# A change to a kernel

A Trainium2 kernel in raw Bass for eight cores. Each change is traced through the code before it is run; then its result is given, and at the end why.

## The inputs

From the reference program:

~~~python
kernel_name = 'mk_cond_resid_d1_seqx_r2_372cbf'
_drawn_inputs = setup_inputs
def setup_inputs(seed: int=0):
    np.random.seed(seed)
    _w = jnp.asarray
    def _rec_inputs():
        import jax
        import jax.numpy as jnp
        _rk = jax.random.key(seed)
        x = -0.0003929 + 0.9999 * jax.random.normal(jax.random.fold_in(_rk, 1), (128, 128, 512), jnp.float32)
        _lenS = 128 - jax.random.randint(jax.random.fold_in(_rk, 7), (128,), 0, max(1, 128 // 4) + 1, jnp.int32)
        _lenS2 = 128 - jax.random.randint(jax.random.fold_in(_rk, 8), (128,), 0, max(1, 128 // 4) + 1, jnp.int32)
        cond_1024 = 0.00782532 + 1.00527 * jax.random.normal(jax.random.fold_in(_rk, 11), (128, 512), jnp.float32)
        return (x, cond_1024)
    x, cond_1024 = _rec_inputs()
    def _L0_cond_setup():
        import jax, jax.numpy as jnp
        import numpy as np
        EPS = 1e-08
        key = jax.random.key(seed)
        ks = jax.random.split(key, 8)
        B, S, D, H = (8, 1024, 512, 512)
        scale = 1.0 / np.sqrt(D)
        return {'input_seq': jax.random.normal(ks[0], (B, S, D), dtype=jnp.float32), 'initial_hidden': jax.random.normal(ks[1], (B, H), dtype=jnp.float32), 'W_f': jax.random.normal(ks[2], (H, D), dtype=jnp.float32) * scale, 'b_f': jnp.zeros((H,), dtype=jnp.float32), 'W_i': jax.random.normal(ks[3], (H, D), dtype=jnp.float32) * scale, 'b_i': jnp.zeros((H,), dtype=jnp.float32), 'W_h': jax.random.normal(ks[4], (H, D), dtype=jnp.float32) * scale, 'b_h': jnp.zeros((H,), dtype=jnp.float32)}
    _L0_cond_all = _L0_cond_setup()
    _L0_cond_in = {k: v for k, v in _L0_cond_all.items() if k in ('W_f', 'b_f', 'W_i', 'b_i', 'W_h', 'b_h')}
    del _L0_cond_all
    return {'x': x, 'cond_1024': cond_1024, 'L0_cond_W_f': _L0_cond_in['W_f'], 'L0_cond_b_f': _L0_cond_in['b_f'], 'L0_cond_W_i': _L0_cond_in['W_i'], 'L0_cond_b_i': _L0_cond_in['b_i'], 'L0_cond_W_h': _L0_cond_in['W_h'], 'L0_cond_b_h': _L0_cond_in['b_h']}
def setup_inputs(seed=0):
    import zlib
    import numpy as np
    out = dict(_drawn_inputs(seed))
    spreads = {'L0_cond_b_f': (0.0, 2.0), 'L0_cond_b_i': (0.0, 2.0), 'L0_cond_b_h': (0.0, 2.0)}
    factors = {'L0_cond_W_f': 3.734, 'L0_cond_W_i': 3.713}
    for name, (base, spread) in spreads.items():
        noise = np.random.default_rng([zlib.crc32(name.encode()), seed]).standard_normal(out[name].shape)
        drawn = base * np.exp(spread * noise) if base else spread * noise
        out[name] = jnp.asarray(drawn.astype(out[name].dtype))
    for name, factor in factors.items():
        out[name] = (out[name] * factor).astype(out[name].dtype)
    return out
~~~

## The kernel

This version passes the check below.

~~~python
from contextlib import ExitStack
import numpy as np
import concourse.bass as bass
import concourse.mybir as mybir
from concourse.bass_utils import run_bass_kernel_spmd
P = 128
F32 = mybir.dt.float32
F32R = mybir.dt.float32r
BF16 = mybir.dt.bfloat16
ALU = mybir.AluOpType
ACT = mybir.ActivationFunctionType
CORES = 8
BATCH, TIME, DIM = 128, 128, 512
HIDDEN = 512
CORE_BATCH = BATCH // CORES
GB = 4
GROUPS = CORE_BATCH // GB
TOK = GB * TIME
KC = DIM // P
HC = HIDDEN // P
UNITS = GROUPS * HC
PAIRS = UNITS // 2
GROUP_PAIRS = HC // 2
W_CHUNKS = 3 * KC
PAD = TIME + 1
ROW = GB * PAD
BANKS = 8
X_SLOTS = 3
WEIGHT_SLOTS = 6
WARM_UPS = 12
EPS = 1e-8
FORGET, INPUT, CAND = range(3)
GATES = (FORGET, INPUT)
assert TIME == P and TOK == 512 and KC == HC == GB == 4 and DIM == HIDDEN
def build(nc, x, w_gates, w_cand, bias_in, cond_in, out):
    ctx = ExitStack()
    with ctx:
        def sb(name, shape, dt=F32):
            return ctx.enter_context(nc.sbuf_tensor(name, shape, dt))
        def sem(name):
            return ctx.enter_context(nc.semaphore(name))
        x_tile = sb("x_tile", [P, 2, KC, TOK])
        x_high = sb("x_high", [P, X_SLOTS, KC, TOK], F32R)
        x_low = sb("x_low", [P, X_SLOTS, KC, TOK], F32R)
        wg_high = sb("wg_high", [P, GROUP_PAIRS, KC, 4 * P], F32R)
        wg_low = sb("wg_low", [P, GROUP_PAIRS, KC, 4 * P], F32R)
        wc_high = sb("wc_high", [P, GROUP_PAIRS, KC, 2 * P], F32R)
        wc_low = sb("wc_low", [P, GROUP_PAIRS, KC, 2 * P], F32R)
        forget = sb("forget", [P, 2, 2, TOK])
        total = sb("total", [P, 2, 2, TOK])
        weight = sb("weight", [P, WEIGHT_SLOTS, 2, TOK])
        retain = sb("retain", [P, 2, 2, ROW])
        left = sb("left", [P, 2, ROW])
        decay = sb("decay", [P, 2, 2, ROW])
        info = sb("info", [P, 2, 2, ROW])
        start_at = sb("start_at", [P, 2, ROW])
        ones_at = sb("ones_at", [P, 2, ROW])
        keep = sb("keep", [P, 2, ROW])
        eps = sb("eps", [P, 1])
        cond = sb("cond", [P, HC, CORE_BATCH])
        bias = sb("bias", [P, 3, HC])
        logit_bank = [
            ctx.enter_context(nc.psum_tensor(f"logits{n}", [P, TOK], F32)) for n in range(BANKS)
        ]
        first_x_loaded = [sem(f"first_x_loaded{c}") for c in range(KC)]
        x_loaded = [None] + [sem(f"x_loaded{g}") for g in range(1, GROUPS)]
        w_loaded = [sem(f"w_loaded{n}") for n in range(W_CHUNKS)]
        bias_loaded = sem("bias_loaded")
        cond_loaded = sem("cond_loaded")
        out_begun = [sem(f"out_begun{g}") for g in range(GROUPS)]
        base_added = [sem(f"base_added{k}") for k in range(PAIRS)]
        info_added = [sem(f"info_added{k}") for k in range(PAIRS)]
        last_added = sem("last_added")
        consts_ready = sem("consts_ready")
        start_ready = sem("start_ready")
        x_high_ready = sem("x_high_ready")
        x_low_ready = sem("x_low_ready")
        w_high_ready = sem("w_high_ready")
        w_low_ready = sem("w_low_ready")
        logits_ready = sem("logits_ready")
        gates_ready = sem("gates_ready")
        gate_sum_ready = sem("gate_sum_ready")
        log_sum_ready = sem("log_sum_ready")
        recip_ready = sem("recip_ready")
        forget_normed = sem("forget_normed")
        input_normed = sem("input_normed")
        retain_ready = sem("retain_ready")
        decay_ready = sem("decay_ready")
        left_ready = sem("left_ready")
        weight_ready = sem("weight_ready")
        cand_gated = sem("cand_gated")
        info_summed = sem("info_summed")
        last = PAIRS - 1
        order = []
        EARLY_AT, EARLY = 4, (0, 1)
        for k in range(PAIRS):
            order += [(u, kind) for u in (2 * k, 2 * k + 1) for kind in GATES]
            if k == EARLY_AT:
                order += [(u, CAND) for j in EARLY for u in (2 * j, 2 * j + 1)]
        order += [(u, CAND) for j in range(PAIRS) if j not in EARLY for u in (2 * j, 2 * j + 1)]
        place = {tile: n for n, tile in enumerate(order)}
        def bank_of(u, kind):
            return logit_bank[place[u, kind] % BANKS]
        def group_of(u):
            return divmod(u, HC)
        def flat(t):
            return t.rearrange("p j s -> p (j s)")
        def padded(t):
            return flat(t).rearrange("p (b s) -> p b s", s=PAD)[:, :, 1:PAD]
        def plain(t):
            return flat(t).rearrange("p (b s) -> p b s", s=TIME)
        def pads(t):
            return flat(t).rearrange("p (b s) -> p b s", s=PAD)[:, :, 0:1]
        def cand_part(t, n):
            q, c = divmod(2 * n, KC)
            return t[:, q, c : c + 2, :].rearrange("p c n -> p (c n)")
        raw = [t[:, s, j, :] for t in (forget, total, weight) for s in range(2) for j in range(2)]
        W_TILES = [
            (wg_high[:, n // KC, n % KC, :], wg_low[:, n // KC, n % KC, :], raw[n]) for n in range(2 * KC)
        ] + [(cand_part(wc_high, n), cand_part(wc_low, n), raw[2 * KC + n]) for n in range(KC)]
        def w_source(n):
            return w_gates[n // KC, n % KC] if n < 2 * KC else w_cand[n - 2 * KC]
        def x_split(g):
            return KC + g
        block = ctx.enter_context(nc.Block())
        @block.sync
        def _(sp):
            for c in range(KC):
                sp.dma_start(x_tile[:, 0, c, :], x[0, :, c, :]).then_inc(first_x_loaded[c], 16)
            for n in range(KC, W_CHUNKS):
                sp.dma_start(W_TILES[n][2], w_source(n)).then_inc(w_loaded[n], 16)
                if n == KC:
                    sp.dma_start(bias[:, :, :], bias_in).then_inc(bias_loaded, 16)
            sp.dma_start(cond[:, :, :], cond_in).then_inc(cond_loaded, 16)
            sp.dma_start(x_tile[:, 1, :, :], x[1]).then_inc(x_loaded[1], 16)
            def begin_out(g):
                to = out[g].rearrange("p h (b s) -> p (h b) s", s=PAD)[:, :, 1:PAD]
                of = x[g].rearrange("p h (b s) -> p (h b) s", s=TIME)
                sp.dma_start(to, of).then_inc(out_begun[g], 16)
            begin_out(0)
            for g in range(2, GROUPS):
                sp.wait_ge(x_high_ready, x_split(g - 2))
                sp.wait_ge(x_low_ready, x_split(g - 2))
                sp.dma_start(x_tile[:, g % 2, :, :], x[g]).then_inc(x_loaded[g], 16)
                begin_out(g - 1)
            begin_out(GROUPS - 1)
            for k in range(PAIRS):
                sp.wait_ge(base_added[k], 16)
            for k in range(PAIRS - 1):
                sp.wait_ge(info_added[k], 16)
            sp.wait_ge(info_added[last], 16)
            sp.wait_ge(last_added, 16)
        @block.gpsimd
        def _(pool):
            def pad_start(k):
                g, q = divmod(k, GROUP_PAIRS)
                if k == 0:
                    pool.wait_ge(cond_loaded, 16)
                    pool.wait_ge(consts_ready, 5)
                else:
                    pool.wait_ge(decay_ready, k)
                nc.gpsimd.tensor_copy(
                    start_at[:, :, :].rearrange("p j (b s) -> p j b s", s=PAD)[:, :, :, 0],
                    cond[:, 2 * q : 2 * q + 2, g * GB : (g + 1) * GB],
                ).then_inc(start_ready, 1)
            def add_base(k):
                g, q = divmod(k, GROUP_PAIRS)
                pool.wait_ge(decay_ready, k + 1)
                pool.wait_ge(out_begun[g], 16)
                pool.dma_start(
                    out[g, :, 2 * q : 2 * q + 2, :], decay[:, k % 2, :, :], accum_op=ALU.add
                ).then_inc(base_added[k], 16)
            def add_info(k):
                g, q = divmod(k, GROUP_PAIRS)
                pool.wait_ge(info_summed, k + 1)
                pool.wait_ge(base_added[k], 16)
                pool.dma_start(
                    out[g, :, 2 * q : 2 * q + 2, :], info[:, k % 2, :, :], accum_op=ALU.add
                ).then_inc(info_added[k], 16)
            def add_last(j):
                g, q = divmod(last, GROUP_PAIRS)
                pool.wait_ge(info_summed, last + j + 1)
                pool.wait_ge(base_added[last], 16)
                pool.dma_start(
                    out[g, :, 2 * q + j, :], info[:, last % 2, j, :], accum_op=ALU.add
                ).then_inc((info_added[last], last_added)[j], 16)
            nc.gpsimd.memset(eps[:, :], EPS).then_inc(consts_ready, 1)
            nc.gpsimd.memset(keep[:, :, :], 1.0).then_inc(consts_ready, 1)
            nc.gpsimd.memset(ones_at[:, :, :], 0.0).then_inc(consts_ready, 1)
            nc.gpsimd.memset(start_at[:, :, :], 0.0).then_inc(consts_ready, 1)
            nc.gpsimd.memset(
                retain[:, :, :, :].rearrange("p k j (b s) -> p (k j b) s", s=PAD)[:, :, 0:1], 0.0
            ).then_inc(consts_ready, 1)
            nc.gpsimd.memset(
                info[:, :, :, :].rearrange("p k j (b s) -> p (k j b) s", s=PAD)[:, :, 0:1], 0.0
            ).then_inc(consts_ready, 1)
            pool.wait_ge(consts_ready, 3)
            nc.gpsimd.memset(pads(keep[:, :, :]), 0.0).then_inc(consts_ready, 1)
            nc.gpsimd.memset(pads(ones_at[:, :, :]), 1.0).then_inc(consts_ready, 1)
            for k in range(PAIRS):
                pad_start(k)
                add_base(k)
                if k == EARLY_AT:
                    for j in EARLY:
                        add_info(j)
            for k in range(len(EARLY), last):
                add_info(k)
            for j in range(2):
                add_last(j)
        @block.scalar
        def _(act):
            def split_high(c):
                act.wait_ge(first_x_loaded[c], 16)
                nc.scalar.copy(x_high[:, 0, c, :], x_tile[:, 0, c, :]).then_inc(x_high_ready, 1)
            def split_group(g):
                act.wait_ge(x_loaded[g], 16)
                if g >= X_SLOTS:
                    act.wait_ge(logits_ready, place[(g - X_SLOTS) * HC + HC - 1, CAND] + 1)
                nc.scalar.copy(
                    x_high[:, g % X_SLOTS, :, :].rearrange("p c t -> p (c t)"),
                    x_tile[:, g % 2, :, :].rearrange("p c t -> p (c t)"),
                ).then_inc(x_high_ready, 1)
            def weights_high(n):
                high, _, rows = W_TILES[n]
                act.wait_ge(w_loaded[n], 16)
                nc.scalar.copy(high, rows).then_inc(w_high_ready, 1)
            def gates(k, j):
                u = 2 * k + j
                h = u % HC
                for kind in GATES:
                    act.wait_ge(logits_ready, place[u, kind] + 1)
                    to = forget[:, k % 2, j, :] if kind == FORGET else weight[:, k % WEIGHT_SLOTS, j, :]
                    nc.scalar.activation(
                        to, bank_of(u, kind)[:, :], ACT.Sigmoid, bias=bias[:, kind, h : h + 1]
                    ).then_inc(gates_ready, 1)
            def recip(k):
                t = flat(total[:, k % 2, :, :])
                act.wait_ge(gate_sum_ready, k + 1)
                nc.scalar.activation(t, t, ACT.Ln, bias=eps[:, 0:1]).then_inc(log_sum_ready, 1)
                act.wait_ge(log_sum_ready, k + 1)
                nc.scalar.activation(t, t, ACT.Exp, scale=-1.0).then_inc(recip_ready, 1)
            def retained(k):
                act.wait_ge(forget_normed, k + 1)
                if k >= 2:
                    act.wait_ge(decay_ready, k - 1)
                    act.wait_ge(left_ready, k - 1)
                nc.scalar.activation(
                    padded(retain[:, k % 2, :, :]), plain(forget[:, k % 2, :, :]), ACT.Identity, bias=eps[:, 0:1]
                ).then_inc(retain_ready, 1)
            def load_sigmoid():
                nc.scalar.preload_act_table_set("sigmoid_and_others")
            def load_log():
                nc.scalar.preload_act_table_set("natural_log_exp_and_others")
            for n in range(KC):
                act.dma_start(W_TILES[n][2], w_source(n)).then_inc(w_loaded[n], 16)
            load_sigmoid()
            for c in range(KC):
                split_high(c)
                weights_high(c)
            for n in range(KC, W_CHUNKS):
                weights_high(n)
            act.wait_ge(bias_loaded, 16)
            act.wait_ge(consts_ready, 8)
            act.wait_ge(w_low_ready, W_CHUNKS)
            gates(0, 0)
            gates(0, 1)
            load_log()
            split_group(1)
            recip(0)
            for k in range(PAIRS - 1):
                load_sigmoid()
                if k + 1 >= WEIGHT_SLOTS:
                    act.wait_ge(cand_gated, 2 * (k + 1 - WEIGHT_SLOTS) + 2)
                gates(k + 1, 0)
                retained(k)
                gates(k + 1, 1)
                load_log()
                if k in (1, 3):
                    split_group((k + 3) // 2)
                recip(k + 1)
            retained(last)
        @block.vector
        def _(dve):
            def first_low(c):
                dve.wait_ge(x_high_ready, c + 1)
                nc.vector.tensor_tensor(
                    x_low[:, 0, c, :], x_tile[:, 0, c, :], x_high.bitcast(F32)[:, 0, c, :], ALU.subtract
                ).then_inc(x_low_ready, 1)
            def group_low(g):
                dve.wait_ge(x_high_ready, x_split(g))
                nc.vector.tensor_tensor(
                    x_low[:, g % X_SLOTS, :, :].rearrange("p c t -> p (c t)"),
                    x_tile[:, g % 2, :, :].rearrange("p c t -> p (c t)"),
                    x_high.bitcast(F32)[:, g % X_SLOTS, :, :].rearrange("p c t -> p (c t)"),
                    ALU.subtract,
                ).then_inc(x_low_ready, 1)
            def weights_low(n):
                high, low, rows = W_TILES[n]
                dve.wait_ge(w_high_ready, n + 1)
                nc.vector.tensor_tensor(low, rows, high.bitcast(F32), ALU.subtract).then_inc(w_low_ready, 1)
            def sum_gates(k):
                dve.wait_ge(gates_ready, 4 * k + 4)
                if k >= 2:
                    dve.wait_ge(input_normed, k - 1)
                nc.vector.tensor_tensor(
                    flat(total[:, k % 2, :, :]),
                    flat(forget[:, k % 2, :, :]),
                    flat(weight[:, k % WEIGHT_SLOTS, :, :]),
                    ALU.add,
                ).then_inc(gate_sum_ready, 1)
            def norm_forget(k):
                dve.wait_ge(recip_ready, k + 1)
                t = flat(forget[:, k % 2, :, :])
                nc.vector.tensor_tensor(t, t, flat(total[:, k % 2, :, :]), ALU.mult).then_inc(forget_normed, 1)
            def norm_input(k):
                dve.wait_ge(recip_ready, k + 1)
                t = flat(weight[:, k % WEIGHT_SLOTS, :, :])
                nc.vector.tensor_tensor(t, t, flat(total[:, k % 2, :, :]), ALU.mult).then_inc(input_normed, 1)
            def decay_base(k):
                dve.wait_ge(retain_ready, k + 1)
                dve.wait_ge(start_ready, k + 1)
                if k >= 2:
                    dve.wait_ge(base_added[k - 2], 16)
                nc.vector.tensor_tensor_scan(
                    flat(decay[:, k % 2, :, :]), flat(retain[:, k % 2, :, :]), flat(start_at[:, :, :]),
                    0.0, ALU.mult, ALU.add,
                ).then_inc(decay_ready, 1)
            def decay_left(k):
                dve.wait_ge(retain_ready, k + 1)
                if k >= 1:
                    dve.wait_ge(weight_ready, k)
                nc.vector.tensor_tensor_scan(
                    flat(left[:, :, :])[:, ::-1], flat(retain[:, k % 2, :, :])[:, ::-1], flat(ones_at[:, :, :])[:, ::-1],
                    1.0, ALU.mult, ALU.add,
                ).then_inc(left_ready, 1)
            def weigh(k):
                dve.wait_ge(left_ready, k + 1)
                dve.wait_ge(input_normed, k + 1)
                t = plain(weight[:, k % WEIGHT_SLOTS, :, :])
                nc.vector.tensor_tensor(t, t, padded(left[:, :, :]), ALU.mult).then_inc(weight_ready, 1)
            def gate_candidate(k, j):
                u = 2 * k + j
                dve.wait_ge(weight_ready, k + 1)
                dve.wait_ge(logits_ready, place[u, CAND] + 1)
                if k >= 2:
                    dve.wait_ge(info_added[k - 2], 16)
                nc.vector.scalar_tensor_tensor(
                    info[:, k % 2, j, :].rearrange("p (b s) -> p b s", s=PAD)[:, :, 1:PAD],
                    bank_of(u, CAND)[:, :].rearrange("p (b s) -> p b s", s=TIME),
                    bias[:, CAND, u % HC : u % HC + 1],
                    weight[:, k % WEIGHT_SLOTS, j, :].rearrange("p (b s) -> p b s", s=TIME),
                    ALU.add, ALU.mult,
                ).then_inc(cand_gated, 1)
            def sum_info(k):
                dve.wait_ge(cand_gated, 2 * k + 2)
                t = flat(info[:, k % 2, :, :])
                nc.vector.tensor_tensor_scan(
                    t, flat(keep[:, :, :]), t, 0.0, ALU.mult, ALU.add
                ).then_inc(info_summed, 1)
            def sum_last(j):
                dve.wait_ge(cand_gated, 2 * last + j + 1)
                t = info[:, last % 2, j, :]
                nc.vector.tensor_tensor_scan(
                    t, keep[:, j, :], t, 0.0, ALU.mult, ALU.add
                ).then_inc(info_summed, 1)
            def result(k):
                gate_candidate(k, 0)
                gate_candidate(k, 1)
                sum_info(k)
            for c in range(KC):
                first_low(c)
                weights_low(c)
            for n in range(KC, W_CHUNKS):
                weights_low(n)
            dve.wait_ge(consts_ready, 8)
            dve.wait_ge(bias_loaded, 16)
            sum_gates(0)
            for k in range(PAIRS - 1):
                norm_forget(k)
                norm_input(k)
                if k == 0:
                    group_low(1)
                if k == EARLY_AT:
                    for j in EARLY:
                        result(j)
                decay_base(k)
                sum_gates(k + 1)
                if k in (1, 3):
                    group_low((k + 3) // 2)
                decay_left(k)
                weigh(k)
            norm_forget(last)
            norm_input(last)
            result(2)
            decay_base(last)
            result(3)
            decay_left(last)
            weigh(last)
            for k in range(4, last):
                result(k)
            for j in range(2):
                gate_candidate(last, j)
                sum_last(j)
        @block.tensor
        def _(pe):
            def bank_freed(n):
                if n < BANKS:
                    return
                u, kind = order[n - BANKS]
                if kind == CAND:
                    pe.wait_ge(cand_gated, u + 1)
                else:
                    pe.wait_ge(gates_ready, 2 * u + kind + 1)
            def weights_of(u, kind, c):
                q, j = divmod(u % HC, 2)
                if kind == CAND:
                    cols = slice(j * P, (j + 1) * P)
                    return wc_high[:, q, c, cols], wc_low[:, q, c, cols]
                cols = slice((2 * j + kind) * P, (2 * j + kind + 1) * P)
                return wg_high[:, q, c, cols], wg_low[:, q, c, cols]
            def warm_up():
                ones = nc.const_aps.tensor(1.0, [P, TOK], BF16)
                for _ in range(WARM_UPS):
                    nc.tensor.matmul(logit_bank[BANKS - 1][:, :], ones[:, 0:P], ones, start=True, stop=True)
            def first_gates():
                tiles = order[:4]
                for c in range(KC):
                    pe.wait_ge(x_high_ready, c + 1)
                    pe.wait_ge(w_high_ready, c + 1)
                    for u, kind in tiles:
                        high, _ = weights_of(u, kind, c)
                        nc.tensor.matmul(
                            bank_of(u, kind)[:, :], high, x_high[:, 0, c, :], start=c == 0, stop=False
                        )
                    pe.wait_ge(x_low_ready, c + 1)
                    for u, kind in tiles:
                        high, _ = weights_of(u, kind, c)
                        nc.tensor.matmul(
                            bank_of(u, kind)[:, :], high, x_low[:, 0, c, :], start=False, stop=False
                        )
                    pe.wait_ge(w_low_ready, c + 1)
                    for u, kind in tiles:
                        _, low = weights_of(u, kind, c)
                        done = nc.tensor.matmul(
                            bank_of(u, kind)[:, :], low, x_high[:, 0, c, :], start=False, stop=c == KC - 1
                        )
                        if c == KC - 1:
                            done.then_inc(logits_ready, 1)
            def project(u, kind):
                s = u // HC % X_SLOTS
                bank = bank_of(u, kind)
                for c in range(KC):
                    high, low = weights_of(u, kind, c)
                    xh, xl = x_high[:, s, c, :], x_low[:, s, c, :]
                    nc.tensor.matmul(bank[:, :], high, xh, start=c == 0, stop=False)
                    nc.tensor.matmul(bank[:, :], high, xl, start=False, stop=False)
                    done = nc.tensor.matmul(bank[:, :], low, xh, start=False, stop=c == KC - 1)
                done.then_inc(logits_ready, 1)
            warm_up()
            first_gates()
            for n in range(4, len(order)):
                u, kind = order[n]
                bank_freed(n)
                if u == 2 and kind == FORGET:
                    pe.wait_ge(w_low_ready, 2 * KC)
                if u == 0 and kind == CAND:
                    pe.wait_ge(w_low_ready, W_CHUNKS)
                if u >= HC and u % HC == 0 and kind == FORGET:
                    pe.wait_ge(x_low_ready, x_split(u // HC))
                project(u, kind)
def program():
    nc = bass.Bass("TRN2", target_bir_lowering=False)
    def dram(name, shape, kind="ExternalInput"):
        return nc.dram_tensor(name + "_dram", shape, F32, kind=kind).ap()
    build(
        nc,
        dram("x", (GROUPS, P, KC, TOK)),
        dram("w_gates", (GROUP_PAIRS, KC, P, 4 * P)),
        dram("w_cand", (KC, P, 4 * P)),
        dram("bias", (P, 3, HC)),
        dram("cond", (P, HC, CORE_BATCH)),
        dram("out", (GROUPS, P, HC, ROW), "ExternalOutput"),
    )
    return nc
def kernel(x, cond_1024, L0_cond_W_f, L0_cond_b_f, L0_cond_W_i, L0_cond_b_i, L0_cond_W_h, L0_cond_b_h):
    nc = program()
    xs = np.asarray(x).reshape(CORES, GROUPS, GB, TIME, KC, P).transpose(0, 1, 5, 4, 2, 3)
    xs = np.ascontiguousarray(xs).reshape(CORES, GROUPS, P, KC, TOK)
    gates = np.stack([np.asarray(L0_cond_W_f), np.asarray(L0_cond_W_i)])
    gates = gates.reshape(2, GROUP_PAIRS, 2, P, KC, P).transpose(1, 4, 5, 2, 0, 3)
    gates = np.ascontiguousarray(gates).reshape(GROUP_PAIRS, KC, P, 4 * P)
    cand = np.asarray(L0_cond_W_h).reshape(GROUP_PAIRS, 2 * P, 2, 2, P).transpose(0, 2, 4, 3, 1)
    cand = np.ascontiguousarray(cand).reshape(KC, P, 4 * P)
    bias = np.stack([np.asarray(L0_cond_b_f), np.asarray(L0_cond_b_i), np.asarray(L0_cond_b_h)])
    bias = np.ascontiguousarray(bias.reshape(3, HC, P).transpose(2, 0, 1))
    conds = np.asarray(cond_1024).reshape(CORES, CORE_BATCH, HC, P).transpose(0, 3, 2, 1)
    conds = np.ascontiguousarray(conds)
    in_maps = [
        {
            "x_dram": xs[k], "w_gates_dram": gates, "w_cand_dram": cand,
            "bias_dram": bias, "cond_dram": conds[k],
        } for k in range(CORES)
    ]
    r = run_bass_kernel_spmd(nc, in_maps, core_ids=list(range(CORES)))
    outs = np.stack([r.results[k]["out_dram"] for k in range(CORES)])
    outs = outs.reshape(CORES, GROUPS, P, HC, GB, PAD)[..., 1:].transpose(0, 1, 4, 5, 3, 2)
    return np.ascontiguousarray(outs).reshape(BATCH, TIME, DIM)
~~~

## The check

Each version is built for the chip and then run in the instruction-level simulator with its race detector on. The run must end, and the outputs must be finite and agree with the reference within bounds. A version can fail by a data race, a semaphore race, a deadlock, NaN or inf, wrong values, a read of memory that it has not written, or a refusal by the build. The simulator fills memory that was never written with NaN and refuses most reads of bytes that still belong to an earlier tile. The race detector takes semaphore waits and drains, with what follows from them, as order. Queue order serves between TensorE's matmuls and transposes, except in the row-tile case below; on another engine it does not order a compute instruction's write after an earlier compute instruction's read, whatever the distance. It also counts as data races, when nothing orders them, two engines on one PSUM bank and 32-partition quadrant, reads included; two matmuls from different row tiles of one tiling mode into one bank and quadrant; and two Pool instructions in which different Q7 cores both read or both write the same 16 partitions, the cores being counted from each operand's start partition. A wait on an engine's compute instruction covers its earlier compute instructions. Most reads of SBUF or PSUM bytes last written under another tensor's name are refused, padding included.

## Change 1, to the kernel above

~~~diff
--- before.py
+++ after.py
@@ -25,9 +25,8 @@
 PAD = TIME + 1
 ROW = GB * PAD
 BANKS = 8
-X_SLOTS = 3
-WEIGHT_SLOTS = 6
-WARM_UPS = 12
+RAW_SLOT = 2
+WARM_UPS = 24
 EPS = 1e-8
 FORGET, INPUT, CAND = range(3)
 GATES = (FORGET, INPUT)
@@ -39,20 +38,18 @@
             return ctx.enter_context(nc.sbuf_tensor(name, shape, dt))
         def sem(name):
             return ctx.enter_context(nc.semaphore(name))
-        x_tile = sb("x_tile", [P, 2, KC, TOK])
-        x_high = sb("x_high", [P, X_SLOTS, KC, TOK], F32R)
-        x_low = sb("x_low", [P, X_SLOTS, KC, TOK], F32R)
+        x_tile = sb("x_tile", [P, KC, ROW])
+        x_high = sb("x_high", [P, GROUPS, KC, TOK], F32R)
+        x_low = sb("x_low", [P, GROUPS, KC, TOK], F32R)
         wg_high = sb("wg_high", [P, GROUP_PAIRS, KC, 4 * P], F32R)
         wg_low = sb("wg_low", [P, GROUP_PAIRS, KC, 4 * P], F32R)
         wc_high = sb("wc_high", [P, GROUP_PAIRS, KC, 2 * P], F32R)
         wc_low = sb("wc_low", [P, GROUP_PAIRS, KC, 2 * P], F32R)
         forget = sb("forget", [P, 2, 2, TOK])
-        total = sb("total", [P, 2, 2, TOK])
-        weight = sb("weight", [P, WEIGHT_SLOTS, 2, TOK])
+        total = sb("total", [P, 2, 2, ROW])
+        weight = sb("weight", [P, PAIRS, 2, TOK])
         retain = sb("retain", [P, 2, 2, ROW])
-        left = sb("left", [P, 2, ROW])
-        decay = sb("decay", [P, 2, 2, ROW])
-        info = sb("info", [P, 2, 2, ROW])
+        state = sb("state", [P, 4, 2, ROW])
         start_at = sb("start_at", [P, 2, ROW])
         ones_at = sb("ones_at", [P, 2, ROW])
         keep = sb("keep", [P, 2, ROW])
@@ -68,9 +65,9 @@
         bias_loaded = sem("bias_loaded")
         cond_loaded = sem("cond_loaded")
         out_begun = [sem(f"out_begun{g}") for g in range(GROUPS)]
-        base_added = [sem(f"base_added{k}") for k in range(PAIRS)]
-        info_added = [sem(f"info_added{k}") for k in range(PAIRS)]
-        last_added = sem("last_added")
+        base_added = [sem(f"base_added{k}") for k in range(PAIRS - 1)]
+        info_added = [sem(f"info_added{k}") for k in range(PAIRS - 1)]
+        last_stored = [sem(f"last_stored{j}") for j in range(2)]
         consts_ready = sem("consts_ready")
         start_ready = sem("start_ready")
         x_high_ready = sem("x_high_ready")
@@ -90,14 +87,12 @@
         weight_ready = sem("weight_ready")
         cand_gated = sem("cand_gated")
         info_summed = sem("info_summed")
+        last_base_ready = sem("last_base_ready")
+        last_ready = sem("last_ready")
+        pads_cleared = sem("pads_cleared")
         last = PAIRS - 1
-        order = []
-        EARLY_AT, EARLY = 4, (0, 1)
-        for k in range(PAIRS):
-            order += [(u, kind) for u in (2 * k, 2 * k + 1) for kind in GATES]
-            if k == EARLY_AT:
-                order += [(u, CAND) for j in EARLY for u in (2 * j, 2 * j + 1)]
-        order += [(u, CAND) for j in range(PAIRS) if j not in EARLY for u in (2 * j, 2 * j + 1)]
+        last_g, last_q = divmod(last, GROUP_PAIRS)
+        order = [(u, kind) for u in range(UNITS) for kind in GATES] + [(u, CAND) for u in range(UNITS)]
         place = {tile: n for n, tile in enumerate(order)}
         def bank_of(u, kind):
             return logit_bank[place[u, kind] % BANKS]
@@ -105,16 +100,26 @@
             return divmod(u, HC)
         def flat(t):
             return t.rearrange("p j s -> p (j s)")
+        def behind_pads(t):
+            return t.rearrange("p (b s) -> p b s", s=PAD)[:, :, 1:PAD]
         def padded(t):
-            return flat(t).rearrange("p (b s) -> p b s", s=PAD)[:, :, 1:PAD]
+            return behind_pads(flat(t))
+        def steps(t):
+            return t.rearrange("p (b s) -> p b s", s=TIME)
         def plain(t):
-            return flat(t).rearrange("p (b s) -> p b s", s=TIME)
+            return steps(flat(t))
         def pads(t):
             return flat(t).rearrange("p (b s) -> p b s", s=PAD)[:, :, 0:1]
+        def sums(k):
+            return flat(total[:, k % 2, :, :])[:, 0 : 2 * TOK]
+        def info_slot(k):
+            return (2, 3, 0)[k % 3]
+        def info_of(k):
+            return state[:, info_slot(k), :, :]
         def cand_part(t, n):
             q, c = divmod(2 * n, KC)
             return t[:, q, c : c + 2, :].rearrange("p c n -> p (c n)")
-        raw = [t[:, s, j, :] for t in (forget, total, weight) for s in range(2) for j in range(2)]
+        raw = [weight[:, s, j, :] for s in range(RAW_SLOT, PAIRS) for j in range(2)]
         W_TILES = [
             (wg_high[:, n // KC, n % KC, :], wg_low[:, n // KC, n % KC, :], raw[n]) for n in range(2 * KC)
         ] + [(cand_part(wc_high, n), cand_part(wc_low, n), raw[2 * KC + n]) for n in range(KC)]
@@ -125,38 +130,42 @@
         block = ctx.enter_context(nc.Block())
         @block.sync
         def _(sp):
+            def load_w(n):
+                sp.dma_start(W_TILES[n][2], w_source(n)).then_inc(w_loaded[n], 16)
+            def begin_out(g):
+                chunks = 2 * last_q if g == last_g else HC
+                sp.dma_start(out[g, :, 0:chunks, :], x[g, :, 0:chunks, :]).then_inc(out_begun[g], 16)
             for c in range(KC):
-                sp.dma_start(x_tile[:, 0, c, :], x[0, :, c, :]).then_inc(first_x_loaded[c], 16)
-            for n in range(KC, W_CHUNKS):
-                sp.dma_start(W_TILES[n][2], w_source(n)).then_inc(w_loaded[n], 16)
-                if n == KC:
-                    sp.dma_start(bias[:, :, :], bias_in).then_inc(bias_loaded, 16)
+                sp.dma_start(x_tile[:, c, :], x[0, :, c, :]).then_inc(first_x_loaded[c], 16)
+                load_w(c)
+            load_w(KC)
+            sp.dma_start(bias[:, :, :], bias_in).then_inc(bias_loaded, 16)
+            for n in range(KC + 1, W_CHUNKS):
+                load_w(n)
             sp.dma_start(cond[:, :, :], cond_in).then_inc(cond_loaded, 16)
-            sp.dma_start(x_tile[:, 1, :, :], x[1]).then_inc(x_loaded[1], 16)
-            def begin_out(g):
-                to = out[g].rearrange("p h (b s) -> p (h b) s", s=PAD)[:, :, 1:PAD]
-                of = x[g].rearrange("p h (b s) -> p (h b) s", s=TIME)
-                sp.dma_start(to, of).then_inc(out_begun[g], 16)
-            begin_out(0)
-            for g in range(2, GROUPS):
-                sp.wait_ge(x_high_ready, x_split(g - 2))
-                sp.wait_ge(x_low_ready, x_split(g - 2))
-                sp.dma_start(x_tile[:, g % 2, :, :], x[g]).then_inc(x_loaded[g], 16)
+            for g in range(1, GROUPS):
+                sp.wait_ge(x_high_ready, x_split(g - 1))
+                sp.wait_ge(x_low_ready, x_split(g - 1))
+                sp.dma_start(x_tile[:, :, :], x[g]).then_inc(x_loaded[g], 16)
                 begin_out(g - 1)
-            begin_out(GROUPS - 1)
-            for k in range(PAIRS):
+            begin_out(last_g)
+            for j in range(2):
+                sp.wait_ge(last_ready, j + 1)
+                sp.dma_start(
+                    out[last_g, :, 2 * last_q + j, :], state[:, info_slot(last), j, :]
+                ).then_inc(last_stored[j], 16)
+            for k in range(last):
                 sp.wait_ge(base_added[k], 16)
-            for k in range(PAIRS - 1):
                 sp.wait_ge(info_added[k], 16)
-            sp.wait_ge(info_added[last], 16)
-            sp.wait_ge(last_added, 16)
+            for j in range(2):
+                sp.wait_ge(last_stored[j], 16)
         @block.gpsimd
         def _(pool):
             def pad_start(k):
                 g, q = divmod(k, GROUP_PAIRS)
                 if k == 0:
                     pool.wait_ge(cond_loaded, 16)
-                    pool.wait_ge(consts_ready, 5)
+                    pool.wait_ge(consts_ready, 6)
                 else:
                     pool.wait_ge(decay_ready, k)
                 nc.gpsimd.tensor_copy(
@@ -168,22 +177,15 @@
                 pool.wait_ge(decay_ready, k + 1)
                 pool.wait_ge(out_begun[g], 16)
                 pool.dma_start(
-                    out[g, :, 2 * q : 2 * q + 2, :], decay[:, k % 2, :, :], accum_op=ALU.add
+                    out[g, :, 2 * q : 2 * q + 2, :], state[:, k % 2, :, :], accum_op=ALU.add
                 ).then_inc(base_added[k], 16)
             def add_info(k):
                 g, q = divmod(k, GROUP_PAIRS)
                 pool.wait_ge(info_summed, k + 1)
                 pool.wait_ge(base_added[k], 16)
                 pool.dma_start(
-                    out[g, :, 2 * q : 2 * q + 2, :], info[:, k % 2, :, :], accum_op=ALU.add
+                    out[g, :, 2 * q : 2 * q + 2, :], info_of(k), accum_op=ALU.add
                 ).then_inc(info_added[k], 16)
-            def add_last(j):
-                g, q = divmod(last, GROUP_PAIRS)
-                pool.wait_ge(info_summed, last + j + 1)
-                pool.wait_ge(base_added[last], 16)
-                pool.dma_start(
-                    out[g, :, 2 * q + j, :], info[:, last % 2, j, :], accum_op=ALU.add
-                ).then_inc((info_added[last], last_added)[j], 16)
             nc.gpsimd.memset(eps[:, :], EPS).then_inc(consts_ready, 1)
             nc.gpsimd.memset(keep[:, :, :], 1.0).then_inc(consts_ready, 1)
             nc.gpsimd.memset(ones_at[:, :, :], 0.0).then_inc(consts_ready, 1)
@@ -192,33 +194,28 @@
                 retain[:, :, :, :].rearrange("p k j (b s) -> p (k j b) s", s=PAD)[:, :, 0:1], 0.0
             ).then_inc(consts_ready, 1)
             nc.gpsimd.memset(
-                info[:, :, :, :].rearrange("p k j (b s) -> p (k j b) s", s=PAD)[:, :, 0:1], 0.0
+                state[:, 2:4, :, :].rearrange("p k j (b s) -> p (k j b) s", s=PAD)[:, :, 0:1], 0.0
             ).then_inc(consts_ready, 1)
             pool.wait_ge(consts_ready, 3)
             nc.gpsimd.memset(pads(keep[:, :, :]), 0.0).then_inc(consts_ready, 1)
             nc.gpsimd.memset(pads(ones_at[:, :, :]), 1.0).then_inc(consts_ready, 1)
             for k in range(PAIRS):
                 pad_start(k)
-                add_base(k)
-                if k == EARLY_AT:
-                    for j in EARLY:
-                        add_info(j)
-            for k in range(len(EARLY), last):
+                if k < last:
+                    add_base(k)
+            pool.wait_ge(base_added[last - 1], 16)
+            nc.gpsimd.memset(pads(state[:, info_slot(2), :, :]), 0.0).then_inc(pads_cleared, 1)
+            for k in range(last):
                 add_info(k)
-            for j in range(2):
-                add_last(j)
         @block.scalar
         def _(act):
             def split_high(c):
                 act.wait_ge(first_x_loaded[c], 16)
-                nc.scalar.copy(x_high[:, 0, c, :], x_tile[:, 0, c, :]).then_inc(x_high_ready, 1)
+                nc.scalar.copy(steps(x_high[:, 0, c, :]), behind_pads(x_tile[:, c, :])).then_inc(x_high_ready, 1)
             def split_group(g):
                 act.wait_ge(x_loaded[g], 16)
-                if g >= X_SLOTS:
-                    act.wait_ge(logits_ready, place[(g - X_SLOTS) * HC + HC - 1, CAND] + 1)
                 nc.scalar.copy(
-                    x_high[:, g % X_SLOTS, :, :].rearrange("p c t -> p (c t)"),
-                    x_tile[:, g % 2, :, :].rearrange("p c t -> p (c t)"),
+                    plain(x_high[:, g, :, :]), padded(x_tile[:, :, :])
                 ).then_inc(x_high_ready, 1)
             def weights_high(n):
                 high, _, rows = W_TILES[n]
@@ -229,12 +226,12 @@
                 h = u % HC
                 for kind in GATES:
                     act.wait_ge(logits_ready, place[u, kind] + 1)
-                    to = forget[:, k % 2, j, :] if kind == FORGET else weight[:, k % WEIGHT_SLOTS, j, :]
+                    to = forget[:, k % 2, j, :] if kind == FORGET else weight[:, k, j, :]
                     nc.scalar.activation(
                         to, bank_of(u, kind)[:, :], ACT.Sigmoid, bias=bias[:, kind, h : h + 1]
                     ).then_inc(gates_ready, 1)
             def recip(k):
-                t = flat(total[:, k % 2, :, :])
+                t = sums(k)
                 act.wait_ge(gate_sum_ready, k + 1)
                 nc.scalar.activation(t, t, ACT.Ln, bias=eps[:, 0:1]).then_inc(log_sum_ready, 1)
                 act.wait_ge(log_sum_ready, k + 1)
@@ -251,8 +248,6 @@
                 nc.scalar.preload_act_table_set("sigmoid_and_others")
             def load_log():
                 nc.scalar.preload_act_table_set("natural_log_exp_and_others")
-            for n in range(KC):
-                act.dma_start(W_TILES[n][2], w_source(n)).then_inc(w_loaded[n], 16)
             load_sigmoid()
             for c in range(KC):
                 split_high(c)
@@ -261,7 +256,6 @@
                 weights_high(n)
             act.wait_ge(bias_loaded, 16)
             act.wait_ge(consts_ready, 8)
-            act.wait_ge(w_low_ready, W_CHUNKS)
             gates(0, 0)
             gates(0, 1)
             load_log()
@@ -269,8 +263,8 @@
             recip(0)
             for k in range(PAIRS - 1):
                 load_sigmoid()
-                if k + 1 >= WEIGHT_SLOTS:
-                    act.wait_ge(cand_gated, 2 * (k + 1 - WEIGHT_SLOTS) + 2)
+                if k + 1 == RAW_SLOT:
+                    act.wait_ge(w_low_ready, W_CHUNKS)
                 gates(k + 1, 0)
                 retained(k)
                 gates(k + 1, 1)
@@ -284,15 +278,14 @@
             def first_low(c):
                 dve.wait_ge(x_high_ready, c + 1)
                 nc.vector.tensor_tensor(
-                    x_low[:, 0, c, :], x_tile[:, 0, c, :], x_high.bitcast(F32)[:, 0, c, :], ALU.subtract
+                    steps(x_low[:, 0, c, :]), behind_pads(x_tile[:, c, :]),
+                    steps(x_high.bitcast(F32)[:, 0, c, :]), ALU.subtract,
                 ).then_inc(x_low_ready, 1)
             def group_low(g):
                 dve.wait_ge(x_high_ready, x_split(g))
                 nc.vector.tensor_tensor(
-                    x_low[:, g % X_SLOTS, :, :].rearrange("p c t -> p (c t)"),
-                    x_tile[:, g % 2, :, :].rearrange("p c t -> p (c t)"),
-                    x_high.bitcast(F32)[:, g % X_SLOTS, :, :].rearrange("p c t -> p (c t)"),
-                    ALU.subtract,
+                    plain(x_low[:, g, :, :]), padded(x_tile[:, :, :]),
+                    plain(x_high.bitcast(F32)[:, g, :, :]), ALU.subtract,
                 ).then_inc(x_low_ready, 1)
             def weights_low(n):
                 high, low, rows = W_TILES[n]
@@ -301,68 +294,80 @@
             def sum_gates(k):
                 dve.wait_ge(gates_ready, 4 * k + 4)
                 if k >= 2:
-                    dve.wait_ge(input_normed, k - 1)
+                    dve.wait_ge(weight_ready, k - 1)
                 nc.vector.tensor_tensor(
-                    flat(total[:, k % 2, :, :]),
+                    sums(k),
                     flat(forget[:, k % 2, :, :]),
-                    flat(weight[:, k % WEIGHT_SLOTS, :, :]),
+                    flat(weight[:, k, :, :]),
                     ALU.add,
                 ).then_inc(gate_sum_ready, 1)
             def norm_forget(k):
                 dve.wait_ge(recip_ready, k + 1)
                 t = flat(forget[:, k % 2, :, :])
-                nc.vector.tensor_tensor(t, t, flat(total[:, k % 2, :, :]), ALU.mult).then_inc(forget_normed, 1)
+                nc.vector.tensor_tensor(t, t, sums(k), ALU.mult).then_inc(forget_normed, 1)
             def norm_input(k):
                 dve.wait_ge(recip_ready, k + 1)
-                t = flat(weight[:, k % WEIGHT_SLOTS, :, :])
-                nc.vector.tensor_tensor(t, t, flat(total[:, k % 2, :, :]), ALU.mult).then_inc(input_normed, 1)
+                t = flat(weight[:, k, :, :])
+                nc.vector.tensor_tensor(t, t, sums(k), ALU.mult).then_inc(input_normed, 1)
             def decay_base(k):
                 dve.wait_ge(retain_ready, k + 1)
                 dve.wait_ge(start_ready, k + 1)
                 if k >= 2:
                     dve.wait_ge(base_added[k - 2], 16)
                 nc.vector.tensor_tensor_scan(
-                    flat(decay[:, k % 2, :, :]), flat(retain[:, k % 2, :, :]), flat(start_at[:, :, :]),
+                    flat(state[:, k % 2, :, :]), flat(retain[:, k % 2, :, :]), flat(start_at[:, :, :]),
                     0.0, ALU.mult, ALU.add,
                 ).then_inc(decay_ready, 1)
             def decay_left(k):
                 dve.wait_ge(retain_ready, k + 1)
-                if k >= 1:
-                    dve.wait_ge(weight_ready, k)
+                dve.wait_ge(forget_normed, k + 1)
+                dve.wait_ge(input_normed, k + 1)
                 nc.vector.tensor_tensor_scan(
-                    flat(left[:, :, :])[:, ::-1], flat(retain[:, k % 2, :, :])[:, ::-1], flat(ones_at[:, :, :])[:, ::-1],
+                    flat(total[:, k % 2, :, :])[:, ::-1],
+                    flat(retain[:, k % 2, :, :])[:, ::-1],
+                    flat(ones_at[:, :, :])[:, ::-1],
                     1.0, ALU.mult, ALU.add,
                 ).then_inc(left_ready, 1)
             def weigh(k):
                 dve.wait_ge(left_ready, k + 1)
-                dve.wait_ge(input_normed, k + 1)
-                t = plain(weight[:, k % WEIGHT_SLOTS, :, :])
-                nc.vector.tensor_tensor(t, t, padded(left[:, :, :]), ALU.mult).then_inc(weight_ready, 1)
+                t = plain(weight[:, k, :, :])
+                nc.vector.tensor_tensor(t, t, padded(total[:, k % 2, :, :]), ALU.mult).then_inc(weight_ready, 1)
+            def last_base():
+                t = flat(state[:, last % 2, :, :])
+                dve.wait_ge(decay_ready, last + 1)
+                dve.wait_ge(x_loaded[last_g], 16)
+                nc.vector.tensor_tensor(
+                    t, t, flat(x_tile[:, 2 * last_q : 2 * last_q + 2, :]), ALU.add
+                ).then_inc(last_base_ready, 1)
             def gate_candidate(k, j):
                 u = 2 * k + j
                 dve.wait_ge(weight_ready, k + 1)
                 dve.wait_ge(logits_ready, place[u, CAND] + 1)
-                if k >= 2:
-                    dve.wait_ge(info_added[k - 2], 16)
+                if k >= 3:
+                    dve.wait_ge(info_added[k - 3], 16)
+                elif k == 2:
+                    dve.wait_ge(pads_cleared, 1)
                 nc.vector.scalar_tensor_tensor(
-                    info[:, k % 2, j, :].rearrange("p (b s) -> p b s", s=PAD)[:, :, 1:PAD],
-                    bank_of(u, CAND)[:, :].rearrange("p (b s) -> p b s", s=TIME),
-                    bias[:, CAND, u % HC : u % HC + 1],
-                    weight[:, k % WEIGHT_SLOTS, j, :].rearrange("p (b s) -> p b s", s=TIME),
-                    ALU.add, ALU.mult,
+                    behind_pads(info_of(k)[:, j, :]), steps(bank_of(u, CAND)[:, :]),
+                    bias[:, CAND, u % HC : u % HC + 1], steps(weight[:, k, j, :]), ALU.add, ALU.mult,
                 ).then_inc(cand_gated, 1)
             def sum_info(k):
                 dve.wait_ge(cand_gated, 2 * k + 2)
-                t = flat(info[:, k % 2, :, :])
+                t = flat(info_of(k))
                 nc.vector.tensor_tensor_scan(
                     t, flat(keep[:, :, :]), t, 0.0, ALU.mult, ALU.add
                 ).then_inc(info_summed, 1)
             def sum_last(j):
                 dve.wait_ge(cand_gated, 2 * last + j + 1)
-                t = info[:, last % 2, j, :]
+                t = info_of(last)[:, j, :]
                 nc.vector.tensor_tensor_scan(
                     t, keep[:, j, :], t, 0.0, ALU.mult, ALU.add
                 ).then_inc(info_summed, 1)
+            def finish_last(j):
+                dve.wait_ge(info_summed, last + j + 1)
+                dve.wait_ge(last_base_ready, 1)
+                t = info_of(last)[:, j, :]
+                nc.vector.tensor_tensor(t, t, state[:, last % 2, j, :], ALU.add).then_inc(last_ready, 1)
             def result(k):
                 gate_candidate(k, 0)
                 gate_candidate(k, 1)
@@ -380,9 +385,6 @@
                 norm_input(k)
                 if k == 0:
                     group_low(1)
-                if k == EARLY_AT:
-                    for j in EARLY:
-                        result(j)
                 decay_base(k)
                 sum_gates(k + 1)
                 if k in (1, 3):
@@ -391,16 +393,18 @@
                 weigh(k)
             norm_forget(last)
             norm_input(last)
-            result(2)
+            result(0)
             decay_base(last)
-            result(3)
+            result(1)
             decay_left(last)
             weigh(last)
-            for k in range(4, last):
+            last_base()
+            for k in range(2, last):
                 result(k)
             for j in range(2):
                 gate_candidate(last, j)
                 sum_last(j)
+                finish_last(j)
         @block.tensor
         def _(pe):
             def bank_freed(n):
@@ -447,11 +451,11 @@
                         if c == KC - 1:
                             done.then_inc(logits_ready, 1)
             def project(u, kind):
-                s = u // HC % X_SLOTS
+                g = u // HC
                 bank = bank_of(u, kind)
                 for c in range(KC):
                     high, low = weights_of(u, kind, c)
-                    xh, xl = x_high[:, s, c, :], x_low[:, s, c, :]
+                    xh, xl = x_high[:, g, c, :], x_low[:, g, c, :]
                     nc.tensor.matmul(bank[:, :], high, xh, start=c == 0, stop=False)
                     nc.tensor.matmul(bank[:, :], high, xl, start=False, stop=False)
                     done = nc.tensor.matmul(bank[:, :], low, xh, start=False, stop=c == KC - 1)
@@ -474,7 +478,7 @@
         return nc.dram_tensor(name + "_dram", shape, F32, kind=kind).ap()
     build(
         nc,
-        dram("x", (GROUPS, P, KC, TOK)),
+        dram("x", (GROUPS, P, KC, ROW)),
         dram("w_gates", (GROUP_PAIRS, KC, P, 4 * P)),
         dram("w_cand", (KC, P, 4 * P)),
         dram("bias", (P, 3, HC)),
@@ -485,7 +489,7 @@
 def kernel(x, cond_1024, L0_cond_W_f, L0_cond_b_f, L0_cond_W_i, L0_cond_b_i, L0_cond_W_h, L0_cond_b_h):
     nc = program()
     xs = np.asarray(x).reshape(CORES, GROUPS, GB, TIME, KC, P).transpose(0, 1, 5, 4, 2, 3)
-    xs = np.ascontiguousarray(xs).reshape(CORES, GROUPS, P, KC, TOK)
+    xs = np.pad(xs, [(0, 0)] * 5 + [(1, 0)]).reshape(CORES, GROUPS, P, KC, ROW)
     gates = np.stack([np.asarray(L0_cond_W_f), np.asarray(L0_cond_W_i)])
     gates = gates.reshape(2, GROUP_PAIRS, 2, P, KC, P).transpose(1, 4, 5, 2, 0, 3)
     gates = np.ascontiguousarray(gates).reshape(GROUP_PAIRS, KC, P, 4 * P)
~~~

### Trace

1. The hunks in order.
- Constants: `X_SLOTS` and `WEIGHT_SLOTS` go, `RAW_SLOT = 2` is added, and `WARM_UPS` becomes 24.
- Buffers: `x_tile` becomes one padded slot and `x_high`/`x_low` get 4 slots. `total` is padded, `weight` has 8 slots, and `state` with 4 slots replaces `decay`, `info` and `left`.
- Semaphores: `base_added` and `info_added` have 7 each. `last_stored`, `last_base_ready`, `last_ready` and `pads_cleared` are new.
- `order`: all 32 gate tiles, then 16 candidates.
- Helpers: `sums`, `info_slot`, `info_of`, and `raw` in weight slots 2..7.
- SP: all weight loads, a single `x_tile`, padded `begin_out`, and the store of the last pair.
- Pool: `state` pads, a clear of slot 0's pads, no `add_last`.
- ACT: padded reads, and a moved `w_low_ready` wait.
- DVE: `decay_left` into `total`, plus `last_base` and `finish_last`.
- PE: index g. Host: x padded to ROW.

2. Space. GROUPS=4, UNITS=16, PAIRS=8, ROW=516. Bytes per partition: x_tile 8256; x_high and x_low 65536; wg 32768; wc 16384; forget 8192; total 8256; weight 32768; retain 8256; state 16512; start_at, ones_at and keep 12384; cond 256, bias 48, eps 4. The sum is 209620. The Trainium skill's SBUF page gives about 208 KiB usable, so about 3,200 bytes remain. Rounding eps and bias to 32-byte multiples adds 44. It fits, with little room.

3. Host layout. After the transpose, axis 5 is TIME, and `[(0, 0)] * 5 + [(1, 0)]` puts one zero before each 128 steps. The reshape gives 4*129=516. `behind_pads` takes 1:129, the real steps. `padded(x_tile)` is [P,16,129] cut to 128, matching `plain(x_high[:, g])` at [P,16,128]. The shapes agree, and the pad bytes arrive by DMA.

4. Is `x_tile` overwritten early? The load of g waits for `x_split(g - 1)` on both high and low. For g=1 that is 4 and 4: the four `split_high` and four `first_low`. For g=2 it is 5, for g=3 it is 6. ACT alone increments the first and DVE alone the second, so no other increment can meet them. Group 3 stays in place, so `last_base` reads group 3 after `wait_ge(x_loaded[last_g], 16)`.

5. Can that chain deadlock? `split_group(1)` needs only the first lows. `group_low(1)` runs in DVE k=0 after recip(0), which follows `split_group(1)`. `split_group(2)` (ACT k=1) needs low 5, from DVE k=0. `split_group(3)` (ACT k=3) needs low 6, from DVE k=1. PE's u=8 waits for low 6, given after sum_gates(2), which needs units 4 and 5 only; u=12 waits for 7, given after sum_gates(4), units 8 and 9. No cycle.

6. Raw weights. `range(2, 8)` with two j gives 12 rows. gates(0) and gates(1) write weight slots 0 and 1, and `forget` and `total` are no longer raw. At k=1, before gates(2), `wait_ge(w_low_ready, W_CHUNKS)` follows all DVE reads, each of which followed the ACT copy and the DMA. Slots 3..7 are covered by the same wait.

7. Banks. n=32 is (0,CAND) and reuses order[24]=(12,FORGET), waiting for `gates_ready` 25; n=39 waits for 32; n=40 waits for `cand_gated` 1; n=47 waits for 8. result(0) waits for `logits_ready` 33, which PE reaches without any candidate being consumed. ACT has drained the gates by then, since gates(7) precede recip(7). The warm-ups write bank 7, and tile 7 is a later TensorE start; a longer queue on one engine adds no conflict.

8. `total` reused for the left scan. For k=0, norm_forget and norm_input read `sums(0)`; `decay_left` waits for `forget_normed` and `input_normed` 1, then writes all 1032 elements. `weigh` waits for `left_ready`. sum_gates(2), in iteration 1, waits for `weight_ready` 1, that is weigh(0), done in iteration 0. sum_gates(7) waits for 6, weigh(5), done. Would ACT's Ln still touch the slot? The norms waited for `recip_ready` k+1. The tail elements 1024..1031 are written by the scan before weigh reads them. Closed.

9. ACT writing `forget[(k+1)%2]` after retained(k-1) read it: recip(k) waited for sum_gates(k), which waited for gates(k,1), issued after retained(k-1). A wait covers the earlier ACT instructions, so this is ordered.

10. `state` slots. Bases use k%2, so base 6 is in slot 0 and base 7 in slot 1. Info for k=0..7 uses 2,3,0,2,3,0,2,3. Can info 2 meet base 6 in slot 0? Pool does `wait_ge(base_added[last - 1], 16)`, clears the pads, and increments `pads_cleared`; gate_candidate(2) waits for it. Earlier bases in that slot were drained, since decay_base(6) waited for `base_added[4]`. Reuses: k=3 waits for info_added[0] (slot 2), 4 for [1] (slot 3), 5 for [2] (slot 0), 6 for [3], 7 for [4]. Each names the right predecessor.

11. Pads of info. Slots 2 and 3 are zeroed before `consts_ready` 8, and DVE waits for 8. In slot 0 the base's pads hold cond values, so the clear matters; it comes before the scan. `keep` is 0 at a pad, so the in-place scan leaves 0 there for the next use.

12. Pool order. After add_base(6), pad_start(7) waits for `decay_ready` 7, then comes base_added[6], which needs out_begun[3]; SP issues that after the load of x[3]. add_info(0) waits for `info_summed` 1, made before decay_base(7). DVE's result(2) waits for a memset that depends on no info. result(3) waits for add_info(0), which is available. decay_base(7) waits for base_added[5] and start_ready 8, both reachable. The initial count of 6 precedes the start_at copy and includes its memset. All Pool operands start at partition 0, so core shares match.

13. DRAM. out[3] chunks 0:2 are begun by SP and accumulated for pair 6. Chunks 2 and 3 are written only by the last stores. Other groups: add_base waits for `out_begun[g]`, and add_info waits for `base_added[k]`. Full semaphore values precede each accumulate, as the DMA page of the Trainium skill asks. The pads of out now receive x zeros, and the host drops them.

14. Last pair. last_base waits for `decay_ready` 8 and adds x chunks 2 and 3 to slot 1; no add_base(7) reads it. sum_info gives 7, so sum_last(0) gives 8; finish_last(0) waits for 8, then adds `state[:, 1, 0, :]`. j=1 waits for 9. `last_ready` 1 and 2 release the two SP stores from slot 3. The result is x + base + info, the same sum in another order. SP then waits for all 7 bases, 7 infos and both stores.

15. Leftover names: `left`, `decay`, `info`, `EARLY`, `X_SLOTS` and `WEIGHT_SLOTS` have no remaining use. base_added indices reach 6 and info_added 6, within length 7. The new vector adds take SBUF inputs starting at partition 0, so no quadrant mismatch arises.

16. Weighing. No fault was found. The riskiest new access is info 2 in slot 0 over base 6 with its cond pads; `pool.wait_ge(base_added[last - 1], 16)` followed by the memset and `dve.wait_ge(pads_cleared, 1)` closes it. The remaining doubt is the roughly 3 KiB of spare SBUF. The forecast is a pass.

Verdict before the run: it passes the check (chance of passing: 90 in 100).

### Result

The version passed the check. It also gave the right result on a Trainium2 chip.

## Why change 1 passed

A near version failed with a data race:

~~~text
RaceCondition: Single-core race (core 0)
WRITE(weight) without proper synchronization with prior op WRITE(weight) that updates w_loaded0 to 16, but this WRITE only waited on w_loaded0 >= 0. Both are SDMA packets (numbered per (queue, engine) ring, over the whole run, in the order their producers registered them): prior is packets on HWDGE queue of Activation (qActDynamicHW) engines 0,1,2,3,4,5,6,7,8,9,10,11,12,13,14,15 (#0 on engine 0); current is packets on HWDGE queue of SP (qSPDynamicHW) engines 0,1,2,3,4,5,6,7,8,9,10,11,12,13,14,15 (#1 on engine 0): different DMA queues, and nothing but a waited semaphore orders packets across qu [cut]
[cut]
~~~

From that version to this one:

~~~diff
--- before.py
+++ after.py
@@ -90,4 +90,5 @@
         last_base_ready = sem("last_base_ready")
         last_ready = sem("last_ready")
+        pads_cleared = sem("pads_cleared")
         last = PAIRS - 1
         last_g, last_q = divmod(last, GROUP_PAIRS)
@@ -203,4 +204,6 @@
                 if k < last:
                     add_base(k)
+            pool.wait_ge(base_added[last - 1], 16)
+            nc.gpsimd.memset(pads(state[:, info_slot(2), :, :]), 0.0).then_inc(pads_cleared, 1)
             for k in range(last):
                 add_info(k)
@@ -246,6 +249,4 @@
             def load_log():
                 nc.scalar.preload_act_table_set("natural_log_exp_and_others")
-            for n in range(KC):
-                act.dma_start(W_TILES[n][2], w_source(n)).then_inc(w_loaded[n], 16)
             load_sigmoid()
             for c in range(KC):
@@ -346,5 +347,5 @@
                     dve.wait_ge(info_added[k - 3], 16)
                 elif k == 2:
-                    dve.wait_ge(base_added[last - 1], 16)
+                    dve.wait_ge(pads_cleared, 1)
                 nc.vector.scalar_tensor_tensor(
                     behind_pads(info_of(k)[:, j, :]), steps(bank_of(u, CAND)[:, :]),
~~~

The nearest breakage is the staging of the raw weights. `raw` now lies in weight slots 2 to 7, and the SP queue alone fills it: `load_w(n)` issues one DMA per row, so `act.wait_ge(w_loaded[n], 16)` means that this row has landed.

The near version kept `act.dma_start(W_TILES[n][2], w_source(n)).then_inc(w_loaded[n], 16)` for the first KC rows beside SP's `load_w(c)`. Two DMAs on different queues wrote one row with no wait between them, and its message names that pair: writes of `weight`, `w_loaded0`, one on Activation's queue and one on SP's. The message states the rule that only a waited semaphore orders packets across queues. The Trainium skill's DMA page adds that two DMAs sharing a semaphore can fill a count of 16 before the earlier one has fully landed. The passing version has only SP's loads.

The same diff also changes slot 0 of `state`. Base 6 leaves cond values at its pads, and the scan for info 2 would carry them forward. `pool.wait_ge(base_added[last - 1], 16)`, the memset of the pads and `dve.wait_ge(pads_cleared, 1)` prevent that. The near version waited only for `base_added[last - 1]`; the code predicts wrong values there (not run, as the race stopped it first).

The trace in hindsight. The forecast was right. Steps 10 and 11 decided the hazard in slot 0: slots 2, 3, 0, 2, 3, 0, 2, 3 for info 0 to 7, base 6 in slot 0, cleared before info 2. Recounted, the space sum of 209620 bytes, the bank waits 25, 32, 1 and 8, and the `weight_ready` waits 1 and 6 all hold. One phrase in step 1 is wrong: `state` replaces only `decay` and `info`, while `left` gives way to `total`, as the step's own DVE line and step 8 say. 

One gap: step 1 does not list the removal of ACT's four weight loads, and step 6 never counts the DMAs behind each `w_loaded[n]`, which is where the near version failed. The run settles the doubt about space and the SP, Pool and DVE wait chain.

To carry over. When loads move from one issuing queue to another, count the DMAs that write each destination and raise each semaphore, and check that the old ones are gone. When a buffer slot passes to a new use, check the pad elements that its scan reads as well as the wait for the old reader.
